# A change to a kernel

A Trainium2 kernel in raw Bass. Each change is traced through the code before it is run; then its result is given, and at the end why.

## The inputs

From the reference program:

~~~python
kernel_name = 'mk_conv_preact_d4_conv_nhwc1024_f3d105'
~~~

The reference program's inputs, by name, type and shape:

~~~text
x: float32 [4, 16, 16, 1024]
L0_conv_Wq: float32 [1024, 1024]
L0_conv_Wk: float32 [1024, 256]
L0_conv_Wv: float32 [1024, 256]
L0_conv_q_gamma: float32 [1024]
L0_conv_q_beta: float32 [1024]
L0_conv_q_mean: float32 [1024]
L0_conv_q_var: float32 [1024]
L0_conv_v_gamma: float32 [256]
L0_conv_v_beta: float32 [256]
L0_conv_v_mean: float32 [256]
L0_conv_v_var: float32 [256]
L0_conv_rel_pos_emb: float32 [31, 31, 256, 1]
L1_conv_Wq_lb: float32 [8, 64, 1024]
L1_conv_Wk_lb: float32 [8, 64, 1024]
L1_conv_Wv_lb: float32 [8, 64, 1024]
L1_conv_Wq_la: float32 [8, 64, 1024]
L1_conv_Wk_la: float32 [8, 64, 1024]
L1_conv_Wv_la: float32 [8, 64, 1024]
L1_conv_Wo: float32 [1024, 1024]
L2_conv_qkv_w: float32 [1024, 3072]
L2_conv_qkv_b: float32 [3072]
L2_conv_proj_w: float32 [1024, 1024]
L2_conv_proj_b: float32 [1024]
L2_conv_rel_pos_h: float32 [111, 64]
L2_conv_rel_pos_w: float32 [55, 64]
L3_conv_filters: float32 [3, 3, 1, 1]
L3_conv_core0: float32 [32, 4]
L3_conv_core1: float32 [64, 64]
L3_conv_core2: float32 [64, 64]
L3_conv_core3: float32 [4, 32]
L3_conv_bias: float32 [1024]
~~~

## The kernel

This version passes the check below. Parts that the changes do not touch are left out, as marked.

~~~python
from contextlib import ExitStack
import numpy as np
import concourse.bass as bass
from concourse import mybir
F32 = mybir.dt.float32
F32R = mybir.dt.float32r
BF16 = mybir.dt.bfloat16
ALU = mybir.AluOpType
ACT = mybir.ActivationFunctionType
AX = mybir.AxisListType.X
P = 128
B = 4
SIDE = 16
N = SIDE * SIDE
T = B * N
C = 1024
CK = C // P
HALF = 512
# ... lines 19 to 40 left out
def build(nc, A, out):
    outer = ExitStack()
    with outer:
        names = [0]
        def sem(name):
            names[0] += 1
            return outer.enter_context(nc.semaphore(f"{name}_{names[0]}"))
        def sb(ctx, name, shape, dt=F32):
            names[0] += 1
            return ctx.enter_context(nc.sbuf_tensor(f"{name}_{names[0]}", shape, dt))
        PS = outer.enter_context(nc.psum_tensor("PS", [P, 8, HALF], F32))
        xT = sb(outer, "xT", [P, CK, T])
        ident = sb(outer, "ident", [P, P])
        gmat = sb(outer, "gmat", [P, P])
        identb = sb(outer, "identb", [P, P], BF16)
        maskb = sb(outer, "maskb", [P, 2, P], BF16)
# ... lines 57 to 88 left out
        def w_split(pool, i, s, waits):
# ... lines 90 to 95 left out
            pool.tensor_tensor(w_lo[:, s, :], w_raw[:, s, :], w_hi[:, s, :].bitcast(F32),
                               ALU.subtract).then_inc(w_ready, 1)
# ... lines 98 to 101 left out
        def chunk_product(n, slot, cc, c, rhs_hi, rhs_lo, banks, first, last, ready=None, used=True,
# ... lines 103 to 105 left out
            w = slice(cc * P, cc * P + P)
# ... lines 107 to 125 left out
        def block_pair(n, rhs_hi, rhs_lo, banks_a, banks_b, ready, before, early=True):
# ... lines 127 to 134 left out
        class Norm:
            def __init__(self, batches):
# ... lines 137 to 142 left out
                self.rows = sem("gn_rows")
# ... lines 144 to 147 left out
                self.hi = sem("xh_ready")
                self.lo = sem("xl_ready")
                self.steps = Count(self.step)
            def chunk_stats(self, c, images=range(B)):
                for b in images:
                    src = xT[:, bass.ds(c, 1), b * N:(b + 1) * N].rearrange("p a n -> p (a n)")
# ... lines 154 to 162 left out
            def size(self, i):
                c0, c1 = self.batches[i]
                return (c1 - c0) * B, slice(c0 * B, c1 * B)
            def squares(self, i):
                n, ks = self.size(i)
                nc.vector.wait_ge(self.aggr, self.batches[i][1])
                self.steps.up(nc.vector.tensor_tensor(sq[:, ks], mv[:, ks, 0], mv[:, ks, 0], ALU.mult))
            def variances(self, i):
                v, steps = nc.vector, self.steps
                n, ks = self.size(i)
# ... lines 173 to 177 left out
                steps.up(v.tensor_tensor(gn[0:n, 2, :], PS[0:n, 6, 4:8], gn[0:n, 1, :], ALU.subtract))
                v.wait_ge(self.step, steps.n)
                steps.up(v.tensor_scalar(gn[0:n, 2, :], gn[0:n, 2, :], 0.0, GN_EPS, ALU.max, ALU.add))
            def to_rows(self, i):
                n, ks = self.size(i)
# ... lines 183 to 185 left out
                nc.vector.scalar_tensor_tensor(gn_row[0:n, 1, :].rearrange("p (g q) -> p g q", g=4), mean, -1.0, rstd,
                                               ALU.mult, ALU.mult).then_inc(self.rows, 1)
            def coefficients(self, i):
                n, ks = self.size(i)
                nc.vector.wait_ge(self.turned, i + 1)
                nc.vector.tensor_copy(coef[:, :, ks], PS[:, 6, 8:8 + 2 * n].rearrange("p (a k) -> p a k", a=2))\
                    .then_inc(self.coef, 1)
            def y(self, eng, c, images, ytmp, done):
                i = next(i for i, (c0, c1) in enumerate(self.batches) if c0 <= c < c1)
                eng.wait_ge(self.coef, i + 1)
                if c >= 2:
                    eng.wait_ge(self.hi, c - 1)
                    eng.wait_ge(self.lo, c - 1)
                for b in images:
                    k = c * B + b
                    dst, src = ytmp[:, c % 2, b * N:(b + 1) * N], xT[:, c, b * N:(b + 1) * N]
# ... lines 202 to 217 left out
            def rest(self, c, xh, xl, ytmp):
                nc.vector.wait_ge(self.y_dve, c + 1)
                nc.vector.wait_ge(self.hi, c + 1)
                nc.vector.tensor_tensor(xl[:, c, :], ytmp[:, c % 2, :], xh[:, c, :].bitcast(F32),
                                        ALU.subtract).then_inc(self.lo, 1)
            def head(self, c, xh, ytmp):
                nc.scalar.wait_ge(self.y_dve, c + 1)
                nc.scalar.wait_ge(self.y_act, c + 1)
                nc.scalar.activation(xh[:, c, :], ytmp[:, c % 2, :], ACT.Copy).then_inc(self.hi, 1)
# ... lines 227 to 234 left out
            def averages(self, i):
                n, ks = self.size(i)
                groups = gmat[:, 0:P:GROUP]
                nc.tensor.wait_ge(self.step, 5 * i + 1)
                nc.tensor.matmul(PS[0:n, 6, 0:4], mv[:, ks, 0], groups, start=True, stop=True)
                nc.tensor.matmul(PS[0:n, 6, 4:8], mv[:, ks, 1], groups, start=True, stop=False)
                nc.tensor.matmul(PS[0:n, 6, 4:8], sq[:, ks], groups, start=False, stop=True).then_inc(self.grouped, 1)
            def turn(self, i):
                n, ks = self.size(i)
                nc.tensor.wait_ge(self.rows, i + 1)
# ... lines 245 to 247 left out
            def power(self, i):
                n, ks = self.size(i)
                nc.gpsimd.wait_ge(self.step, 5 * i + 5)
                nc.gpsimd.tensor_tensor(gn[0:n, 3, :], gn[0:n, 2, :], neghalf[0:n, 0:4], ALU.pow).then_inc(self.rstd, 1)
            def ready(self, c, lo):
                if lo:
                    nc.tensor.wait_ge(self.lo, c + 1)
                else:
                    nc.tensor.wait_ge(self.hi, c + 1)
# ... lines 257 to 262 left out
def layer0(nc, A, outer, g):
    PS, xT, zeros, ident, gmat, identb, maskb = (g[x] for x in ("PS", "xT", "zeros", "ident", "gmat", "identb", "maskb"))
    bn, bias, neghalf, ttA, ttB, r2c = (g[x] for x in ("bn", "bias", "neghalf", "ttA", "ttB", "r2c"))
    sem, sb, norms, consts_in, x_in = (g[x] for x in ("sem", "sb", "norms", "consts_in", "x_in"))
    block_product, block_pair, w_used = g["block_product"], g["block_pair"], g["w_used"]
    norm = norms[0]
    with ExitStack() as keep:
        Qs = sb(keep, "Qs", [P, 2, B * HEADS0 * N])
        VT = sb(keep, "VT", [P, 2, T])
        ks = sb(keep, "ks", [P, B, 2, N])
        ET = sb(keep, "ET", [P, 2, 961])
        et_in = sem("et_in")
        with ExitStack() as ctx:
            xh = sb(ctx, "xh", [P, CK, T], F32R)
            xl = sb(ctx, "xl", [P, CK, T], F32R)
            ytmp = sb(ctx, "ytmp", [P, 2, T])
            qT = sb(ctx, "qT", [P, 2, T])
            KT = sb(ctx, "KT", [P, 2, T])
# ... lines 281 to 290 left out
            q_evac = sem("q_evac")
# ... lines 292 to 298 left out
            with nc.Block() as block:
# ... lines 300 to 321 left out
                def _(dve):
# ... lines 323 to 325 left out
                    def after(c):
                        if c == 0:
                            dve.wait_ge(consts_in, 16 * 3)
                            dve.wait_ge(gn_consts, 16 * 2)
                            nc.vector.tensor_copy(identb[:, :], ident[:, :]).then_inc(q_placed, 1)
                            nc.vector.tensor_copy(maskb[:, :, :], maskf[:, :, :])
# ... lines 332 to 346 left out
                        if c == 6:
                            dve.wait_ge(bn_step, 3)
                            nc.vector.tensor_tensor(bns[:, 3, :], bn[:, 10:20], bns[:, 3, :], ALU.subtract).then_inc(bn_step, 1)
# ... lines 350 to 357 left out
                    def soft_k(b):
# ... lines 359 to 364 left out
                        for jp in range(2):
                            last = nc.vector.tensor_scalar(ks[:, b, jp, :], ks[:, b, jp, :], krec[:, b, jp:jp + 1],
# ... lines 367 to 385 left out
                def _(act):
# ... lines 387 to 398 left out
                    for i, (dst, at) in enumerate(((VT[:, 0, :], 0), (VT[:, 1, :], 2), (KT[:, 0, :], 0), (KT[:, 1, :], 2))):
                        act.wait_ge(w_used, (3, 4, 6, 8)[i])
                        src = PS[:, at:at + 2, :].rearrange("p a n -> p (a n)")
# ... lines 402 to 404 left out
                        else:
                            dst = dst.rearrange("p (b j t) -> p b t j", b=B, j=4)
                            src = src.rearrange("p (b t j) -> p b t j", b=B, j=4)
                            ins = nc.scalar.activation(dst, src, ACT.Copy)
                        ins.then_inc(vk_evac, 1)
                    def exp_k(b):
                        act.wait_ge(k_max, b + 1)
                        for jp in range(2):
                            last = nc.scalar.activation(ks[:, b, jp, :], PS[:, 6 + b % 2, jp * N:jp * N + N], ACT.Exp,
                                                        bias=kmax[:, b, jp:jp + 1], accum_out=ksum[:, b, jp:jp + 1])
                        last.then_inc(k_exp, 1)
                    def evac_q(jp):
                        for k in range(4):
                            n = 4 * jp + k
                            at = 2 * (k % 2)
                            act.wait_ge(w_used, 2 * n + 10)
                            nc.scalar.activation(qT[:, k % 2, :], PS[:, at:at + 2, :].rearrange("p a n -> p (a n)"),
                                                 ACT.Identity, bias=bns[:, 3, bass.ds(n, 1)],
                                                 scale=bns[:, 2, bass.ds(n, 1)]).then_inc(q_evac, 1)
# ... lines 424 to 428 left out
                def _(pe):
# ... lines 430 to 440 left out
                    def transpose_k(b):
                        for jp in range(2):
                            for mc in range(2):
                                src = KT[:, mc, b * N + jp * P:b * N + jp * P + P]
                                m = nc.tensor.transpose(PS[:, 6 + b % 2, jp * N + mc * P:jp * N + mc * P + P], src, ident[:, :])
                        m.then_inc(k_tr, 1)
                    def transpose_q(n, k):
                        pe.wait_ge(q_evac, n + 1)
# ... lines 449 to 454 left out
                    for jp in range(2):
# ... lines 456 to 459 left out
                        for k in range(4):
                            n = 4 * jp + k
                            if n >= 2:
                                pe.wait_ge(q_evac, n - 1)
# ... lines 464 to 467 left out
        with ExitStack() as ctx:
            AT = sb(ctx, "AT", [P, 2, B * HEADS0 * N])
            G = sb(ctx, "G", [P, 2, 8, DY * SIDE])
            A2 = sb(ctx, "A2", [P, 4, 8, N])
# ... lines 472 to 506 left out
            bank_of = [i % 8 if kind != "Y" else (0, 1, 2, 3, 4, 5, 7)[i % 7] for i, (kind, _, _) in enumerate(groups)]
# ... lines 508 to 533 left out
            def read_out(eng, name):
                for i, (kind, d, e) in enumerate(groups):
# ... lines 536 to 549 left out
                    if kind in "GK":
                        ins = nc.scalar.activation(dst, src, ACT.Copy) if name == "act" else nc.vector.tensor_copy(dst, src)
# ... lines 552 to 558 left out
                    else:
                        b, vt, nh = d
                        v = xT[:, :, b * N:(b + 1) * N].rearrange("p (h v) n -> p v h n", v=2)[:, vt, 2 * nh:2 * nh + 2, :]
# ... lines 562 to 565 left out
            def shift(eng, u, ys):
                for i in range(8 * u, 8 * u + 8):
                    evacuated(eng, i)
                for y in ys:
                    rows = slice(16 * y, 16 * y + 16)
                    eng.dma_start(A2[rows, u, :, :], G[rows, u % 2, :, (7 - y) * SIDE:(7 - y) * SIDE + N])\
                        .then_inc(shifted[u], 16)
            with nc.Block() as block:
# ... lines 574 to 583 left out
                def _(pool):
# ... lines 585 to 603 left out
                    def factor(term_of, n, split, lo):
# ... lines 605 to 612 left out
                        adds.up(nc.gpsimd.tensor_tensor(split[lo, :], total[lo, 0:n], split[lo, :].bitcast(F32), ALU.subtract))
                        pool.wait_ge(add_done, adds.n)
                    factor(term_of_a, 256, ttA[:, :], slice(64, 96))
                    for half in range(2):
                        factor(term_of_b(half), HALF, ttB[:, half * HALF:half * HALF + HALF], slice(32, 64))
# ... lines 618 to 626 left out
                def _(pe):
                    pe.wait_ge(et_in, 16)
                    for i, (kind, d, _) in enumerate(groups):
# ... lines 630 to 632 left out
                        if kind == "G":
# ... lines 634 to 636 left out
                            for jp in range(2):
                                lhs = Qs[:, jp, x * N + yg * P:x * N + yg * P + P]
                                rhs = ET[:, jp, :].rearrange("p (a b) -> p a b", a=31)[:, d0:d0 + DY, 15 - x:31 - x]
                                m = nc.tensor.matmul(bank[:, 0:DY * SIDE], lhs, rhs, start=jp == 0, stop=jp == 1)
                        elif kind == "K":
                            b, mc, nh = d
                            for jp in range(2):
                                rhs = Qs[:, jp, :].rearrange("p (x y g) -> p x y g", x=SIDE, y=SIDE)[
                                    :, 8 * nh:8 * nh + 8, :, HEADS0 * b:HEADS0 * b + HEADS0]
                                m = nc.tensor.matmul(bank, ks[:, b, jp, mc * P:mc * P + P], rhs,
# ... lines 647 to 653 left out
                        else:
# ... lines 655 to 657 left out
                            for mc in range(2):
                                m = nc.tensor.matmul(bank, VT[:, mc, b * N + vt * P:b * N + vt * P + P],
# ... lines 660 to 666 left out
def layer12(nc, A, outer, g, layer):
    PS, xT, ident, identb, maskb, bias = (g[x] for x in ("PS", "xT", "ident", "identb", "maskb", "bias"))
    sem, sb, norms, w_used = (g[x] for x in ("sem", "sb", "norms", "w_used"))
    chunk_product, block_product, block_pair = g["chunk_product"], g["block_product"], g["block_pair"]
    norm = norms[layer]
    masked = layer == 1
    n0 = HB0 if masked else HB0 + HB1
    per_pass = 16 if masked else 8
    n1 = n0 + (HB1 if masked else HB2)
    PJ, S, PT, O = (0, 1), 2, 4, 6
# ... lines 677 to 679 left out
    def spans(ahead):
        if not masked:
            return ((0, N), (0, N))
        return ((0, N), (P, N)) if ahead else ((0, P), (0, N))
    def tiles(ahead):
        at, r = 0, []
        for kt in range(2):
            for qt in range(2):
                lo, hi = spans(ahead)[qt]
                if lo <= kt * P < hi:
                    r.append((kt, qt, at))
                    at += P
        return r
    with ExitStack() as ctx:
        xh = sb(ctx, "xh", [P, CK, T], F32R)
        xl = sb(ctx, "xl", [P, CK, T], F32R)
        ytmp = sb(ctx, "ytmp", [P, 2, T])
        o_shape = [P, CK, HALF] if masked else [P, PAIRS // 2, T]
        oh = sb(ctx, "oh", o_shape, F32R)
        ol = sb(ctx, "ol", o_shape, F32R)
        vT = sb(ctx, "vT", [P, T])
        v = sb(ctx, "v", [P, CK, P])
        prob = sb(ctx, "prob", [P, 2, 2, N])
        probT = sb(ctx, "probT", [P, 4, HALF])
        nmax = sb(ctx, "nmax", [P, 2, 2])
# ... lines 705 to 712 stand in the diff
            qp = sb(ctx, "qp", [P, T])
            q = sb(ctx, "qa", [KROWS, 2, T])
            k = sb(ctx, "ka", [KROWS, 2, T])
            rel = sb(ctx, "rel", [P, 2, 64])
            kb = sb(ctx, "kb", [P, PAIRS])
        v_evac = sem("v_evac")
        v_tr = sem("v_tr")
        v_ready = sem("v_ready")
        q_evac = sem("q_evac")
        qa_evac = sem("qa_evac")
        k_evac = sem("k_evac")
        v_half = sem("v_half")
        k_half = sem("k_half")
        k_first = sem("k_first")
        rel_done = sem("rel_done")
        split_done = sem("split_done")
        relh_evac = sem("relh_evac")
        relw_evac = sem("relw_evac")
        s_done = sem("s_done")
        p_max = sem("p_max")
        p_exp = sem("p_exp")
# ... lines 734 to 743 left out
        zeroed = sem("zeroed")
# ... lines 745 to 759 left out
        def sum_banks(half, s):
            if masked:
                return (s if half else S + s,)
# ... lines 763 to 766 left out
        def k_banks(more):
            return (S, S + 1) if more else (S, 0)
        with nc.Block() as block:
            @block.sync
            def _(sp):
                if not masked:
                    sp.dma_start(rel[:, :, :], A["rel"].rearrange("a p n -> p a n")).then_inc(tables_in, 16)
                    for hh in range(2):
                        sp.dma_start(k[64:KROWS, hh, :], A["hot"]).then_inc(tables_in, 16)
                g["w_loads"](sp, n0 + 2, min(n1 + 2, HB_TOTAL))
            @block.gpsimd
            def _(pool):
                if not masked:
                    g["w_splits"](pool, n0, n0 + 2)
                    pool.wait_ge(g["w_ready"], n0 + 2)
                    nc.gpsimd.memset(q[64:96, :, :], 0.0).then_inc(zeroed, 1)
                    pool.wait_ge(zeroed, 1)
                norm.power(1)
                g["w_splits"](pool, n0 + 2, n1)
                norms[layer + 1].power(0)
            @block.scalar
            def _(act):
                norm.on_scalar(xh, ytmp)
                if not masked:
                    act.wait_ge(zeroed, 1)
                def take_q(j, n, ahead=None):
# ... lines 793 to 802 stand in the diff
                def step(j, ahead, more):
                    n = q_block(j, ahead)
                    if not masked:
                        act.wait_ge(rel_done, j + 1)
                        for bank in range(2):
                            for hh in range(2):
                                src = PS[32 * hh:32 * hh + SIDE, O + bank, :].rearrange("p (h b w) -> p h b w", h=8, b=B)
                                dst = q[64:64 + SIDE, hh, :].rearrange("p (b h w) -> p h b w", b=B, h=SIDE)[
                                    :, 8 * bank:8 * bank + 8, :, :]
                                last = nc.scalar.activation(dst, src, ACT.Copy)
                        last.then_inc(relh_evac, 1)
                    def evac_k(half):
                        bank, part = k_banks(more)[half], slice(half * HALF, half * HALF + HALF)
                        if half:
                            act.wait_ge(w_used, n + 4)
                        else:
                            act.wait_ge(k_half, j + 1)
                        if masked:
                            last = nc.scalar.activation(kh[:, part], PS[:, bank, :], ACT.Copy, scale=SCALE)
                        else:
                            for hh in range(2):
                                rows = slice(64 * hh, 64 * hh + 64)
                                last = nc.scalar.activation(k[0:64, hh, part], PS[rows, bank, :], ACT.Identity,
                                                            bias=kb[rows, bass.ds(j, 1)], scale=SCALE)
                        last.then_inc(k_evac, 1)
                    if masked:
                        evac_k(0)
                    if more:
                        evac_k(1)
                    def evac_t(u):
                        act.wait_ge(t_done, 8 * j + u + 1)
                        w = P * len(tiles(ahead))
                        nc.scalar.activation(probT[:, u % 4, 0:w], PS[:, PT + u % 2, 0:w], ACT.Copy).then_inc(t_evac, 1)
                    for u in range(UNITS):
                        if u == 3 and not more:
                            evac_k(1)
                        act.wait_ge(p_max, 8 * j + u + 1)
                        for qt, (lo, hi) in enumerate(spans(ahead)):
                            last = nc.scalar.activation(prob[:, u % 2, qt, lo:hi], PS[:, S + u % 2, qt * N + lo:qt * N + hi],
                                                        ACT.Exp, bias=nmax[:, u % 2, qt:qt + 1],
                                                        accum_out=psum_[:, u % 2, qt:qt + 1])
                        last.then_inc(p_exp, 1)
                        if u:
                            evac_t(u - 1)
                    evac_t(UNITS - 1)
                pairs(act, take_q, step, lambda half: None)
            @block.vector
            def _(dve):
                nc.vector.memset(nmax[:, :, :], 0.0).then_inc(sum_done, 2)
                nc.vector.memset(psum_[:, :, :], 0.0).then_inc(o_ready, 1)
                def last_stats():
                    if masked:
                        for c in (5, 7):
                            norm.chunk_stats(c, (B - 1,)).then_inc(norm.stats, 1)
                    else:
                        norm.chunk_stats(7).then_inc(norm.stats, 1)
                def after(c):
                    if c == 0:
                        norm.aggregate(*(((5, 7), 32) if masked else ((6, 7), CK)))
                        norm.squares(1)
                    if c == 1:
                        norm.variances(1)
                    if c == 2:
# ... lines 866 to 875 stand in the diff
                    nc.vector.tensor_scalar(kb[:, :], bias[:, 8:16], SCALE, None, ALU.mult).then_inc(kb_ready, 1)
                def evac_v(j, used, bank):
                    for half in range(2):
                        part = slice(half * HALF, half * HALF + HALF)
                        if bank == 0 and half == 0:
                            dve.wait_ge(v_half, j)
                        else:
                            dve.wait_ge(w_used, used)
                        if masked:
                            ins = nc.vector.tensor_copy(vT[:, part], PS[:, bank + half, :])
                        else:
                            ins = nc.vector.tensor_scalar(vT[:, part], PS[:, bank + half, :], bias[:, bass.ds(j + 16, 1)],
                                                          None, ALU.add)
                    ins.then_inc(v_evac, 1)
                def evac_o(j, half, grp):
                    dve.wait_ge(o_done, 2 * j + grp + 1)
                    jl = j - half * (PAIRS // 2)
                    src = PS[:, O + grp, :]
                    if masked:
                        src = src.rearrange("p (b r c) -> p b r c", b=2, c=CK)
                        hi, lo = (t[:, :, :].rearrange("p c (b j r) -> p b j r c", b=B, j=4)[
                            :, 2 * grp:2 * grp + 2, bass.ds(jl, 1), :, :].rearrange("p b j r c -> p b (j r) c") for t in (oh, ol))
                    else:
                        hi, lo = (t[:, bass.ds(jl, 1), HALF * grp:HALF * grp + HALF].rearrange("p a n -> p (a n)") for t in (oh, ol))
                    nc.vector.tensor_copy(hi, src).then_inc(o_hi, 1)
                    dve.wait_ge(o_hi, 2 * j + grp + 1)
                    nc.vector.tensor_tensor(lo, src, hi.bitcast(F32), ALU.subtract).then_inc(o_ready, 1)
# ... lines 903 to 913 stand in the diff
                            last = nc.vector.tensor_scalar(q[0:64, hh, :], PS[rows, 0:2, :].rearrange("p a n -> p (a n)"),
                                                           bias[rows, bass.ds(j, 1)], None, ALU.add)
                        last.then_inc(qa_evac, 1)
                def step(j, ahead, more):
                    n = q_block(j, ahead)
                    def rest_of_k(half):
                        part = slice(half * HALF, half * HALF + HALF)
                        dve.wait_ge(k_evac, 2 * j + half + 1)
                        nc.vector.scalar_tensor_tensor(kl[:, part], PS[:, k_banks(more)[half], :], SCALE,
                                                       kh[:, part].bitcast(F32), ALU.mult, ALU.subtract).then_inc(split_done, 1)
                    dve.wait_ge(v_tr, j + 1)
                    nc.vector.tensor_copy(v[:, :, :].rearrange("p a n -> p (a n)"),
                                          PS[:, PT:PT + 2, :].rearrange("p a n -> p (a n)")).then_inc(v_ready, 1)
                    if masked:
                        rest_of_k(0)
                        if more:
                            rest_of_k(1)
                    else:
                        dve.wait_ge(rel_done, j + 1)
                        for bank in range(2):
                            for hh in range(2):
                                src = PS[64 + 32 * hh:64 + 32 * hh + SIDE, O + bank, :].rearrange("p (w b h) -> p w b h", w=8, b=B)
                                dst = q[96:96 + SIDE, hh, :].rearrange("p (b h w) -> p w b h", b=B, h=SIDE)[
# ... lines 937 to 940 left out
                        for hh in range(2):
                            rows = slice(64 * hh, 64 * hh + 64)
                            last = nc.vector.tensor_scalar(k[0:64, hh, 0:HALF], PS[rows, S, :], SCALE, kb[rows, bass.ds(j, 1)],
                                                           ALU.mult, ALU.add)
                        last.then_inc(k_first, 1)
                    for u in range(UNITS):
                        unit = 8 * j + u + 1
                        if masked and u == 3 and not more:
                            rest_of_k(1)
                        dve.wait_ge(s_done, unit)
                        if masked:
                            for qt, (lo, hi) in enumerate(spans(ahead)):
                                last = nc.vector.tensor_reduce(nmax[:, u % 2, qt:qt + 1], PS[:, S + u % 2, qt * N + lo:qt * N + hi],
                                                               AX, ALU.max, negate=True)
                        else:
                            last = nc.vector.tensor_reduce(nmax[:, u % 2, :], PS[:, S + u % 2, :].rearrange("p (a n) -> p a n", a=2),
                                                           AX, ALU.max, negate=True)
                        last.then_inc(p_max, 1)
                        if more and u == UNITS - 2:
                            evac_v(j + 1, n + 6, 0)
                        dve.wait_ge(p_exp, unit)
                        nc.vector.reciprocal(prec[:, u % 2, :], psum_[:, u % 2, :]).then_inc(p_rec, 1)
                        dve.wait_ge(p_rec, unit)
                        for qt, (lo, hi) in enumerate(spans(ahead)):
# ... lines 965 to 971 stand in the diff
                    base = 2 + CK * half
                    n = pass_block(half)
                    def sums(o, s):
                        x = xT[:, bass.ds(o, 1), :]
                        if masked:
                            dve.wait_ge(w_used, n + 2 * o + 2)
                            x = x.rearrange("p a (b r) -> p (a b) r", b=B)[:, :, half * P:half * P + P]
                            nc.vector.tensor_tensor(x, PS[:, sum_banks(half, s)[0], :].rearrange("p (b r) -> p b r", b=B), x, ALU.add)\
                                .then_inc(sum_done, 1)
                        else:
                            dve.wait_ge(w_used, n + o + 1)
                            x = x.rearrange("p a n -> p (a n)")
                            src = PS[:, sum_banks(half, s)[0]:sum_banks(half, s)[1] + 1, :].rearrange("p a n -> p (a n)")
                            if half:
                                ins = nc.vector.scalar_tensor_tensor(x, src, bias[:, bass.ds(o + 24, 1)], x, ALU.add, ALU.add)
                            else:
                                ins = nc.vector.tensor_tensor(x, src, x, ALU.add)
                            ins.then_inc(sum_done, 1)
# ... lines 990 to 1006 left out
                        stats(6)
                        nxt.to_rows(0)
                        sums(7, 1)
                        nxt.coefficients(0)
                        dve.wait_ge(sum_done, base + CK)
                evac_v(0, n0 + 3, S)
                pairs(dve, take_q, step, out_pass)
            @block.tensor
            def _(pe):
                def before(c, slot):
                    if (c, slot) == (0, 1):
                        norm.averages(1)
                    if (c, slot) == (3, 0):
                        norm.turn(1)
                block_pair(n0, xh, xl, (S, S + 1), PJ, norm.ready, before)
                if not masked:
                    pe.wait_ge(tables_in, 48)
                def scores(j, u, ahead):
                    b, hh = u // 2, u % 2
# ... lines 1026 to 1041 stand in the diff
                        m = nc.tensor.transpose(PS[:, PT + u % 2, at:at + P], prob[:, u % 2, qt, kt * P:kt * P + P], ident[:, :])
                    m.then_inc(t_done, 1)
                def outputs(j, u0, ahead):
                    b, bank = u0 // 2, O + u0 // 4
                    pe.wait_ge(t_evac, 8 * j + u0 + 2)
                    if not masked:
                        for kt in range(2):
                            for hh in range(2):
                                m = nc.tensor.matmul(PS[64 * hh:64 * hh + 64, bank, (b % 2) * N:(b % 2) * N + N],
                                                     v[:, 2 * b + kt, 64 * hh:64 * hh + 64],
                                                     probT[:, (u0 + hh) % 4, kt * N:kt * N + N],
                                                     start=kt == 0, stop=kt == 1)
                    else:
                        whole, part = (1, 0) if ahead else (0, 1)
                        w_at, p_at, p_col = (P, 0, 0) if ahead else (0, N, 64)
                        for u in (u0, u0 + 1):
                            hh, col = u % 2, (u % 4) * P
                            for kt, at, width, to in ((whole, w_at, N, col), (part, p_at, P, col + p_col)):
                                for r in range(2):
                                    m = nc.tensor.matmul(PS[64 * r:64 * r + 64, bank, to:to + width // 2],
                                                         v[:, 2 * b + kt, 64 * hh:64 * hh + 64],
                                                         probT[:, u % 4, at + r:at + width:2],
                                                         start=kt == whole, stop=kt == part)
                    if u0 % 4 == 2:
                        m.then_inc(o_done, 1)
                def take_q(j, n, ahead=None):
                    pe.wait_ge(v_evac, j + 1)
                    if ahead is None:
                        return
                    block_product(n, xh, xl, PJ, range(0, 1))
                    transposed(j - 1, UNITS - 2, ahead)
                    outputs(j - 1, UNITS - 4, ahead)
                    block_product(n, xh, xl, PJ, range(1, 2))
                    transposed(j - 1, UNITS - 1, ahead)
                    block_product(n, xh, xl, PJ, range(2, 3))
                    outputs(j - 1, UNITS - 2, ahead)
                    block_product(n, xh, xl, PJ, range(3, CK))
                def step(j, ahead, more):
                    n = q_block(j, ahead)
# ... lines 1081 to 1084 left out
                    k_bank = (S, S + 1) if more else (S,)
                    block_product(n + 2, xh, xl, k_bank, range(4), used=more)
                    pe.wait_ge(q_evac, j + 1)
                    pe.wait_ge(qa_evac, j + 1)
                    if not masked:
                        pe.wait_ge(o_ready, 2 * j + 1)
                        for i in range(SIDE):
                            bank, cols = O + i // 8, slice((i % 8) * 64, (i % 8) * 64 + 64)
                            of_row = qp[:, :].rearrange("p (b h w) -> p h b w", b=B, h=SIDE)[:, i, :, :]
                            of_col = qp[:, :].rearrange("p (b h w) -> p w b h", b=B, h=SIDE)[:, i, :, :]
                            nc.tensor.matmul(PS[0:48, bank, cols], rel[:, 0, 15 - i:63 - i], of_row, start=True, stop=True)
                            m = nc.tensor.matmul(PS[64:112, bank, cols], rel[:, 1, 15 - i:63 - i], of_col, start=True, stop=True)
                        m.then_inc(rel_done, 1)
                    block_product(n + 2, xh, xl, k_bank, range(4, CK), used=more, first_bank=k_half)
                    def next_v(c):
                        if more:
                            chunk_product(n + 4 + c // 4, c // 4, c % 4, c, xh, xl, PJ, c == 0, c == CK - 1,
                                          first_bank=v_half if c == CK - 1 else None)
                    def second_half(chunks):
# ... lines 1104 to 1109 stand in the diff
                    for u in range(UNITS):
                        if u in ((0, 1) if more else (0, 4)):
                            half = int(u > 0)
                            if masked:
                                pe.wait_ge(k_evac, 2 * j + half + 1)
                                pe.wait_ge(split_done, 2 * j + half + 1)
                            else:
                                pe.wait_ge(k_evac if half else k_first, j + 1)
                        scores(j, u, ahead)
                        if u < 3:
                            second_half(range(3 * u, min(3 * u + 3, CK)))
                        if u:
                            if u == 1:
                                next_v(1)
                            if u < UNITS - 1:
                                next_v(u + 1)
                            if u == 1:
                                pe.wait_ge(v_ready, j + 1)
                            if not more or u < UNITS - 1:
                                transposed(j, u - 1, ahead)
                        if u in ((3, 5) if more else (3, 5, 7)):
                            outputs(j, u - 3, ahead)
                    if not more:
                        first_out_block(range(0, 2))
# ... lines 1134 to 1139 stand in the diff
                            chunk_product(pass_block(1), 0, c, c, oh, ol, sum_banks(1, 0), c == 0, c == 3)
                def out_pass(half):
                    pe.wait_ge(o_ready, 8 * half + 9)
                    n = pass_block(half)
                    def out_block(o, s, begin=0):
                        pe.wait_ge(sum_done, CK * half + o + 1)
                        if half == 0 and 0 in sum_banks(half, s):
                            pe.wait_ge(q_evac, PAIRS // 2 + 1)
                            pe.wait_ge(qa_evac, PAIRS // 2 + 1)
                        if masked:
                            block_product(n + 2 * o, oh, ol, sum_banks(half, s))
                        else:
                            for c in range(begin, 4):
                                chunk_product(n + o, s, c, c, oh, ol, sum_banks(half, s), c == 0, c == 3)
                    if half:
                        out_block(0, 0, begin=0 if masked else 3)
                        out_block(1, 1)
                    with pe.Fori(half, CK // 2 - half) as i:
                        for s in range(2):
# ... lines 1159 to 1167 left out
def layer3(nc, A, out, outer, g):
    PS, xT, bias, ttA, ttB, r2c = (g[x] for x in ("PS", "xT", "bias", "ttA", "ttB", "r2c"))
    sem, sb, norms = (g[x] for x in ("sem", "sb", "norms"))
# ... lines 1171 to 1174 left out
    with ExitStack() as ctx:
        xh = sb(ctx, "xh", [P, CK, T], F32R)
        xl = sb(ctx, "xl", [P, CK, T], F32R)
        ytmp = sb(ctx, "ytmp", [P, 2, T])
# ... lines 1179 to 1181 left out
        K = sb(ctx, "K", [P, 2, N])
        Kh = sb(ctx, "Kh", [P, 2, N], F32R)
        Kl = sb(ctx, "Kl", [P, 2, N], F32R)
        kt = sb(ctx, "kt", [P, 2, N])
# ... lines 1186 to 1190 left out
        act_out = ytmp[:, :, 0:2 * N].rearrange("p a (s n) -> p a s n", s=2)
# ... lines 1192 to 1205 left out
        with nc.Block() as block:
            @block.sync
            def _(sp):
# ... lines 1209 to 1211 left out
                for b in range(B):
                    for i in range(STORES):
                        sp.wait_ge(x_final, 4 * b + 4 // STORES * (i + 1))
                        cs = slice(CK // STORES * i, CK // STORES * (i + 1))
                        sp.dma_start(out.rearrange("c p t -> p c t")[:, cs, b * N:(b + 1) * N],
                                     xT[:, cs, b * N:(b + 1) * N]).then_inc(stored, 16)
                sp.wait_ge(stored, 16 * B * STORES)
            @block.gpsimd
            def _(pool):
# ... lines 1221 to 1256 left out
                nc.gpsimd.tensor_tensor(Kl[:, :, :], K[:, :, :], Kh[:, :, :].bitcast(F32), ALU.subtract).then_inc(k_ready, 1)
# ... lines 1258 to 1263 left out
            def _(act):
                def head_of_m(c):
                    for i in range(2 * c, 2 * c + 2):
                        act.wait_ge(m_done, i + 1)
                        src, hi, _ = m_views(i)
                        nc.scalar.activation(hi, src, ACT.Copy).then_inc(m_hi, 1)
# ... lines 1270 to 1275 left out
                def relu(b):
                    for op in range(4):
# ... lines 1278 to 1281 left out
                        for s in range(2):
                            o = 2 * op + s
                            last = nc.scalar.activation(act_out[:, i % 2, s, :], PS[:, 4 + i % 4, s * N:s * N + N],
                                                        ACT.Relu, bias=bias[:, 32 + o:33 + o])
                        last.then_inc(relu_done, 1)
                for b in range(B):
                    for tt in range(2):
                        act.wait_ge(u_done, 4 * b + 2 * tt + 2)
                        for oh in range(2):
                            nc.scalar.activation(u_view(xh, b, tt, oh), PS[:, 2 * tt + oh, :].rearrange("p (c n) -> p c n", c=4),
                                                 ACT.Copy).then_inc(u_hi, 1)
# ... lines 1293 to 1296 left out
            def _(dve):
                def rest_of_m(c):
                    for i in range(2 * c, 2 * c + 2):
                        dve.wait_ge(m_hi, i + 1)
                        src, hi, lo = m_views(i)
                        nc.vector.tensor_tensor(lo, src, hi.bitcast(F32), ALU.subtract).then_inc(m_lo, 1)
# ... lines 1303 to 1317 left out
                def add(b):
                    for op in range(4):
                        i = 4 * b + op
                        dve.wait_ge(relu_done, i + 1)
                        x = xT[:, 2 * op:2 * op + 2, b * N:(b + 1) * N]
                        nc.vector.tensor_tensor(x, act_out[:, i % 2, :, :], x, ALU.add).then_inc(x_final, 1)
                for b in range(B):
                    for i in range(4):
                        tt, oh = i // 2, i % 2
                        dve.wait_ge(u_hi, 4 * b + i + 1)
                        nc.vector.tensor_tensor(u_view(xl, b, tt, oh), PS[:, i, :].rearrange("p (c n) -> p c n", c=4),
                                                u_view(xh, b, tt, oh).bitcast(F32), ALU.subtract).then_inc(u_lo, 1)
# ... lines 1330 to 1333 left out
            def _(pe):
# ... lines 1335 to 1348 left out
                def channel_product(b):
# ... lines 1350 to 1353 left out
                    for c, tt, oh in order:
# ... lines 1355 to 1357 left out
                        cols = slice((2 * b + tt) * P, (2 * b + tt) * P + P)
                        for k, (x, w) in enumerate(((xh, Mh), (xh, Ml), (xl, Mh))):
# ... lines 1360 to 1365 left out
                def convolution(b):
                    for op in range(4):
# ... lines 1368 to 1374 left out
                        for s in range(2):
                            o = 2 * op + s
                            for tt in range(2):
                                cols = slice((2 * b + tt) * P, (2 * b + tt) * P + P)
                                for k, (u, w) in enumerate(((xh, Kh), (xl, Kh), (xh, Kl))):
                                    m = nc.tensor.matmul(PS[:, 4 + i % 4, s * N:s * N + N], u[:, o, cols], w[:, tt, :],
# ... lines 1381 to 1387 left out
def lay_out(v):
    def f(name):
        return np.asarray(v[name])
    def chunks(a):
        return a.T.reshape(CK, P, -1)
    def cols(a):
        return a.reshape(-1, P).T
    def block(w, d):
        return w[:, d:d + P].reshape(2, 4, P, P).transpose(0, 2, 1, 3).reshape(2, P, HALF)
    def rows(w):
        return w.reshape(-1, C).T
# ... lines 1399 to 1414 left out
    q1, k1, v1 = (np.concatenate([rows(f(f"L1_conv_W{x}_lb")), rows(f(f"L1_conv_W{x}_la"))], axis=1) for x in "qkv")
    wo = f("L1_conv_Wo").T
# ... lines 1417 to 1422 left out
    for i, name in enumerate(("L2_conv_rel_pos_h", "L2_conv_rel_pos_w")):
        table = f(name)[30::-1].T
        rel[i, 0:64, 0:31] = table
        rel[i, 64:128, 32:63] = table
    t = np.arange(N)
    hot = np.zeros((48, T), np.float32)
# ... lines 1429 to 1443 left out
    return {
        "x": chunks(f("x").reshape(T, C)),
# ... lines 1446 to 1463 left out
def kernel(**inputs):
# ... lines 1465 to 1472 left out
    out = nc.dram_tensor("out_x", (CK, P, T), F32, kind="ExternalOutput").ap()
    build(nc, args, out)
    r = _run(nc, [arrays], core_ids=[0])
    return np.ascontiguousarray(r.results[0]["out_x"].reshape(C, T).T).reshape(B, SIDE, SIDE, C)
~~~

## The check

Each version is built for the chip and then run in the instruction-level simulator with its race detector on. The run must end, and the outputs must be finite and agree with the reference within bounds. A version can fail by a data race, a semaphore race, a deadlock, NaN or inf, wrong values, a read of memory that it has not written, or a refusal by the build. The simulator fills memory that was never written with NaN and refuses most reads of bytes that still belong to an earlier tile.

## Change 1, to the kernel above

~~~diff
--- before.py
+++ after.py
@@ -705,8 +705,8 @@
         psum_ = sb(ctx, "psum", [P, 2, 2])
         prec = sb(ctx, "prec", [P, 2, 2])
         if masked:
-            qh = sb(ctx, "qh", [P, 2, T], F32R)
-            ql = sb(ctx, "ql", [P, 2, T], F32R)
+            qh = sb(ctx, "qh", [P, T], F32R)
+            ql = sb(ctx, "ql", [P, T], F32R)
             kh = sb(ctx, "kh", [P, T], F32R)
             kl = sb(ctx, "kl", [P, T], F32R)
         else:
@@ -793,10 +793,7 @@
                     both = PS[:, 0:2, :].rearrange("p a n -> p (a n)")
                     act.wait_ge(w_used, n + 2)
                     if masked:
-                        for hh in range(2):
-                            rows = slice(64 * hh, 64 * hh + 64)
-                            last = nc.scalar.activation(qh[rows, hh, :], PS[rows, 0:2, :].rearrange("p a n -> p (a n)"), ACT.Copy)
-                        last.then_inc(q_evac, 1)
+                        nc.scalar.activation(qh[:, :], both, ACT.Copy).then_inc(q_evac, 1)
                     else:
                         nc.scalar.activation(qp[:, :], both, ACT.Identity, bias=bias[:, bass.ds(j, 1)])\
                             .then_inc(q_evac, 1)
@@ -866,10 +863,6 @@
                         norm.to_rows(1)
                     if c == 3:
                         norm.coefficients(1)
-                    if c in (4, 5) and masked:
-                        t = (qh, ql)[c - 4]
-                        nc.vector.memset(t[64:P, 0, :].bitcast(F32), 0.0)
-                        nc.vector.memset(t[0:64, 1, :].bitcast(F32), 0.0).then_inc(zeroed, 1)
                 norm.on_vector(xh, xl, ytmp, after, flush=(0,), wait_for_first=last_stats)
                 if not masked:
                     dve.wait_ge(zeroed, 1)
@@ -903,11 +896,8 @@
                 def take_q(j, n, ahead=None):
                     dve.wait_ge(q_evac, j + 1)
                     if masked:
-                        for hh in range(2):
-                            rows = slice(64 * hh, 64 * hh + 64)
-                            last = nc.vector.tensor_tensor(ql[rows, hh, :], PS[rows, 0:2, :].rearrange("p a n -> p (a n)"),
-                                                           qh[rows, hh, :].bitcast(F32), ALU.subtract)
-                        last.then_inc(qa_evac, 1)
+                        nc.vector.tensor_tensor(ql[:, :], PS[:, 0:2, :].rearrange("p a n -> p (a n)"), qh[:, :].bitcast(F32),
+                                                ALU.subtract).then_inc(qa_evac, 1)
                     else:
                         for hh in range(2):
                             rows = slice(64 * hh, 64 * hh + 64)
@@ -965,7 +955,7 @@
                             last = nc.vector.tensor_scalar(prob[:, u % 2, qt, lo:hi], prob[:, u % 2, qt, lo:hi],
                                                            prec[:, u % 2, qt:qt + 1], None, ALU.mult)
                         last.then_inc(p_norm, 1)
-                        if u == 5:
+                        if u == (6 if masked else 5):
                             evac_o(j, int(ahead), 0)
                     evac_o(j, int(ahead), 1)
                 def out_pass(half):
@@ -1026,16 +1016,26 @@
                     for qt, (lo, hi) in enumerate(spans(ahead)):
                         at = qt * N
                         qs, ks = slice(b * N + qt * P, b * N + qt * P + P), slice(b * N + lo, b * N + hi)
-                        if not masked:
-                            m = nc.tensor.matmul(PS[:, S + u % 2, at + lo:at + hi], q[:, hh, qs], k[:, hh, ks],
-                                                 start=True, stop=True)
-                        else:
-                            for i, (x, y) in enumerate(((qh, kh), (qh, kl), (ql, kh))):
-                                nc.tensor.matmul(PS[:, S + u % 2, at + lo:at + hi], x[:, hh, qs], y[:, ks],
-                                                 start=i == 0, stop=False)
-                            m = nc.tensor.matmul(PS[:, S + u % 2, at + qt * P:at + qt * P + P], identb[:, :],
-                                                 maskb[:, int(ahead), :], start=False, stop=True)
+                        m = nc.tensor.matmul(PS[:, S + u % 2, at + lo:at + hi], q[:, hh, qs], k[:, hh, ks],
+                                             start=True, stop=True)
                     m.then_inc(s_done, 1)
+                def scores_of_both(j, b, ahead):
+                    if b:
+                        pe.wait_ge(p_exp, 8 * j + 2 * b)
+                    for qt, (lo, hi) in enumerate(spans(ahead)):
+                        at = qt * N
+                        qs, ks = slice(b * N + qt * P, b * N + qt * P + P), slice(b * N + lo, b * N + hi)
+                        for i, (x, y) in enumerate(((qh, kh), (qh, kl), (ql, kh))):
+                            for hh in range(2):
+                                rows = slice(64 * hh, 64 * hh + 64)
+                                nc.tensor.matmul(PS[:, S + hh, at + lo:at + hi], x[rows, qs], y[rows, ks],
+                                                 start=i == 0, stop=False, skip_group_check=True)
+                    for hh in range(2):
+                        for qt in range(2):
+                            at = qt * N + qt * P
+                            m = nc.tensor.matmul(PS[:, S + hh, at:at + P], identb[:, :], maskb[:, int(ahead), :],
+                                                 start=False, stop=True, skip_group_check=True)
+                        m.then_inc(s_done, 1)
                 def transposed(j, u, ahead):
                     pe.wait_ge(p_norm, 8 * j + u + 1)
                     for kt, qt, at in tiles(ahead):
@@ -1104,6 +1104,9 @@
                         if not more:
                             block_product(n + 2, xh[:, :, HALF:T], xl[:, :, HALF:T], (0,), chunks)
                     next_v(0)
+                    if masked:
+                        heads_in_pairs(j, ahead, more, next_v, second_half)
+                        return
                     if not masked:
                         pe.wait_ge(relh_evac, j + 1)
                         pe.wait_ge(relw_evac, j + 1)
@@ -1134,6 +1137,31 @@
                         transposed(j, UNITS - 1, ahead)
                         first_out_block(range(2, 3))
                         outputs(j, UNITS - 2, ahead)
+                def heads_in_pairs(j, ahead, more, next_v, second_half):
+                    for b in range(B):
+                        if b in (0, 2):
+                            pe.wait_ge(k_evac, 2 * j + b // 2 + 1)
+                            pe.wait_ge(split_done, 2 * j + b // 2 + 1)
+                        scores_of_both(j, b, ahead)
+                        if b == 0:
+                            next_v(1)
+                            next_v(2)
+                            second_half(range(0, 6))
+                            pe.wait_ge(v_ready, j + 1)
+                        else:
+                            next_v(2 * b + 1)
+                            if b == 1:
+                                second_half(range(6, CK))
+                            transposed(j, 2 * b - 2, ahead)
+                            if b < 3:
+                                next_v(2 * b + 2)
+                            transposed(j, 2 * b - 1, ahead)
+                            if b >= 2:
+                                outputs(j, 2 * b - 4, ahead)
+                    if not more:
+                        for u in (6, 7):
+                            transposed(j, u, ahead)
+                            outputs(j, 2 * u - 8, ahead)
                 def first_out_block(chunks):
                     if not masked:
                         for c in chunks:
~~~

### Trace

1. The hunks in order.
 - The masked layer's `qh` and `ql` shrink from [P, 2, T] to [P, T].
 - ACT's `take_q` writes `qh` in one instruction, with `q_evac` +1.
 - The DVE memsets of the unused half rows and their `zeroed` increments go.
 - DVE's `take_q` writes `ql` once, with `qa_evac` +1.
 - `evac_o(j, ..., 0)` moves from u == 5 to u == 6 for masked.
 - `scores` becomes non-masked only. `scores_of_both` writes banks S = 2 and S+1 = 3 for one image, with `s_done` +2.
 - The masked `step` enters `heads_in_pairs` and returns. That function holds new waits on `k_evac` and `split_done` and a new order of `next_v`, `second_half`, `transposed` and `outputs`.

2. New `qh`, `ql`. Could rows be read that nobody writes? ACT writes all 128 partitions and 1024 columns from banks 0 and 1, and DVE writes the same span of `ql`. PE waits for `q_evac` j+1 and `qa_evac` j+1 in `step`. The score operands are `x[rows, qs]` and `y[rows, ks]`, both on partitions 0:64 or both on 64:128, so the zero padding is no longer needed. The subtraction has one PSUM input and one SBUF input, which is legal. The `zeroed` increments of the masked layer go with the memsets. The printed ACT and DVE waits on `zeroed` sit under `if not masked`, and the Pool wait does too. Lines 1081 to 1084 are left out, so nothing is concluded from them.

3. Row tiles in `scores_of_both`. Do matmuls of rows 0:64 and 64:128 overlap in one bank? hh = 0 goes to bank 2 and hh = 1 to bank 3, so the two row tiles have separate banks. This closes.

4. Semaphore counts of the units. b = 0 gives `s_done` 8j+1 and 8j+2, and b = 3 ends at 8j+8, which matches DVE's `unit` for u = 0..7. Bank reuse: b = 1 waits for `p_exp` 8j+2, so units 0 and 1 have been read by the exponential, which follows the maximum. b = 3 waits for 8j+6. These reuses are ordered.

5. Is there a cycle among PE, ACT and DVE? ACT does exp(u), then `evac_t(u-1)`. For b = 2 PE needs exp(3), which sits after `evac_t(1)`. In fact ACT's order is exp(2), evac_t(1), exp(3), and `transposed(j, 1)` was issued at b = 1. For b = 3 exp(5) needs evac_t(3), and `transposed(j, 3)` was issued at b = 2. `outputs(j, 2)` comes at b = 3 after transposed 5 and raises `o_done` to 2j+1. DVE asks for it after normalising u = 6, whose scores were issued at the start of b = 3. `evac_v(j + 1, ...)` at u = 6 needs `next_v(7)`, which is issued at b = 3 right after the scores. No cycle shows.

6. `probT` slots. `evac_t(4)` writes slot 0. `outputs(j, 0)` is issued at b = 2, before `transposed(j, 4)` at b = 3, so its reads precede the transpose that releases the evacuation. `outputs(j, 2)` likewise precedes transposed 6. These close.

7. The first trip against the k banks. `k_banks(more)` returns `(S, S + 1) if more else (S, 0)`. With `more` true, the k projection leaves its columns 0:512 in bank 2 and 512:1024 in bank 3. ACT runs `evac_k(0)`, then `evac_k(1)`, which reads `PS[:, 3, :]` and raises `k_evac` to 2j+2. DVE runs `rest_of_k(0)`, then `rest_of_k(1)`, which waits for `k_evac` 2j+2, reads `PS[:, 3, :]` and raises `split_done` to 2j+2. Both halves must leave their bank before scores go in.
 The old loop had `if u in ((0, 1) if more else (0, 4))` with `half = int(u > 0)`. At u = 1, the first write of bank 3, it waited for `k_evac` and `split_done` 2j+2.
 The new loop has `if b in (0, 2)` with targets `2 * j + b // 2 + 1`. At b = 0 it waits for 2j+1 of each, then `scores_of_both(j, 0, ahead)` writes `PS[:, S + hh, ...]` with hh = 1, bank 3. Target 2j+2 is awaited only at b = 2.

8. Does something else order bank 3? For j = 0, `k_evac` 1 and `split_done` 1 are raised by the half 0 instructions. `evac_k(1)` and `rest_of_k(1)` come later in their queues, and nothing PE has waited for by then comes from either of them. `if b: pe.wait_ge(p_exp, ...)` is skipped at b = 0. `next_v(0)` writes the PJ banks 0 and 1, whose release comes from `q_evac` and `qa_evac`, both raised before the k evacuation. `v_ready` is waited for after these scores, and DVE raises it before `rest_of_k(0)` anyway. The hole stays open: the hh = 1 matmul is issued one matmul after the hh = 0 one, while DVE may not yet have started reading bank 3. The Trainium skill's PSUM page says that hardware does not arbitrate two engines on one bank and quadrant; a collision is an error and readers get wrong data. The lost k half also corrupts images 2 and 3.

9. Is `more` ever true in the masked layer? ACT has `if masked: evac_k(0)` and `if more: evac_k(1)`, DVE nests `if more: rest_of_k(1)` under `masked`, and `evac_v(j + 1, ...)` needs `more` to supply every further pair. With `more` false the second half is in bank 0 and b = 2 is the right place, so the fault belongs to the continuing pairs.

10. The accumulation bits. Each bank holds qt = 0 at columns 0:256 and qt = 1 at 256:512, all in 2 KiB. For qt = 1 the i = 0 matmul has `start=True`. By the same skill page that clears the bits of the whole bank on the written quadrants, the qt = 0 columns included. The mask matmuls now run after both qt. For qt = 0 the mask at 0:128 comes with `start=False` on cleared bits, so it overwrites the scores instead of adding. The old code added each mask before the next start. This gives finite wrong probabilities, and `skip_group_check=True` marks where a group check would have looked.

11. Weighing. Two faults stand. The bank 3 access between PE and the ACT and DVE reads has no order on any schedule and arises in the first pair with `more`, where the race detector is on. The overwritten diagonal scores would show only in the final comparison. The forecast is a data race, with wrong values behind it.

Verdict before the run: it fails with a data race (chance of passing: 3 in 100).

### Result

The version failed with a data race.

~~~text
PsumBankConflict: PSUM bank conflict (core 0): PE WRITE(PS) and the earlier Activation READ(PS) both use PSUM bank 3, partitions 0-31, and nothing orders them: the earlier instruction is Activation instruction #105 and engine PE is only synchronized with Activation instructions through #104.
Prior Instruction I-2203 : ACT Activation wait:S[w_used_26]>=30 out=[dt.float32r@kh_146_set+512:[[1024, 128], [1, 512]]] in=[dt.float32@PS_set+1536:[[4096, 128], [1, 512]], 0, 0.125, 0] func=ActivationFunctionType.Copy  update:S[k_evac_153]++1
Current Instruction I-3554 :  PE Matmult out=[dt.float32@PS_set+1536:[[4096, 128], [1, 128]]] in=[dt.float32r@kh_146_set+65536:[[1024, 64], [1, 128]], dt.float32r@qh_144_set+65536:[[1024, 64], [1, 128]]] start_tensor_calc=True stop_tensor_calc=False tile_size=(64, 128) tile_position=(64, 0) 
~~~

## Trying a fix

Steps 7 and 8 found it: Activation #105 is `evac_k(1)` reading bank 3, and PE, synchronized through #104, writes it for hh = 1. With `more`, b = 0 must await 2j+2 on both semaphores. Step 10's displaced masks need their old place before qt = 1's start.

~~~diff
--- before.py
+++ after.py
@@ -1031,10 +1031,9 @@
                                 nc.tensor.matmul(PS[:, S + hh, at + lo:at + hi], x[rows, qs], y[rows, ks],
                                                  start=i == 0, stop=False, skip_group_check=True)
-                    for hh in range(2):
-                        for qt in range(2):
-                            at = qt * N + qt * P
-                            m = nc.tensor.matmul(PS[:, S + hh, at:at + P], identb[:, :], maskb[:, int(ahead), :],
-                                                 start=False, stop=True, skip_group_check=True)
-                        m.then_inc(s_done, 1)
+                        for hh in range(2):
+                            m = nc.tensor.matmul(PS[:, S + hh, at + qt * P:at + qt * P + P], identb[:, :],
+                                                 maskb[:, int(ahead), :], start=False, stop=True, skip_group_check=True)
+                            if qt:
+                                m.then_inc(s_done, 1)
                 def transposed(j, u, ahead):
                     pe.wait_ge(p_norm, 8 * j + u + 1)
@@ -1140,7 +1139,8 @@
                 def heads_in_pairs(j, ahead, more, next_v, second_half):
                     for b in range(B):
-                        if b in (0, 2):
-                            pe.wait_ge(k_evac, 2 * j + b // 2 + 1)
-                            pe.wait_ge(split_done, 2 * j + b // 2 + 1)
+                        if b in ((0,) if more else (0, 2)):
+                            half = int(more or b > 0)
+                            pe.wait_ge(k_evac, 2 * j + half + 1)
+                            pe.wait_ge(split_done, 2 * j + half + 1)
                         scores_of_both(j, b, ahead)
                         if b == 0:
~~~

Both k halves leave banks 2 and 3 before the first scores when `more` holds; neither evacuation needs those scores, so no cycle arises. Without `more`, the second wait stays at b = 2. Each mask now adds while its score bits are set, and `s_done` still rises twice per image. The remaining risk is a hidden fault in the new order of row tiles or in left-out waits, which seems modest. Chance of passing: 85 in 100.

The patched version passed the check.

The run passed and bears out the patch as a whole; the patched version was not run on a chip. The two waits cure the PE-to-ACT hazard in bank 3 and, by the code, the DVE one. The moved masks follow the PSUM rule, but no run tested that hunk alone. With `more`, image 0's hh = 0 scores now also wait for the half in bank 3, an overlap given up; the old loop let unit 0 start first. By the PSUM page, `start` limited to qt = 0 would have mended the masks too.

## Why change 1 failed

The deciding rule is that two engines on one bank and quadrant need an order between them. The message reports that order missing, and the Trainium skill's PSUM page gives the reason: hardware does not arbitrate, raises PSUM_COLLISION, and colliding reads mostly return wrong data. The old loop protected bank 3 with `(0, 1) if more`, awaiting 2j+2 before u = 1 first touched it. PE could also overwrite the k half before it is read, so a chip could be harmed (not run).

The trace in hindsight. The trace's forecast of a data race was right. Steps 7 and 8 decided it, and both hold. The message settles the ACT half of the pair; the unordered `rest_of_k(1)` read on DVE is not named and was not run separately. Step 8's claim that nothing else orders the bank leans partly on left-out bodies of the product helpers, and the message bears it out for ACT. Step 10's second fault, the `start` of qt = 1 clearing the bits before the qt = 0 mask, follows from the PSUM page, but no run showed it alone.

To carry over. When PE work on two PSUM banks is merged into one step, check that the new writes are ordered after the last access by another engine to each bank, for every bank layout such as `more` true and false. If masks are moved behind several column groups of one bank, recount which `start` clears their bits.
